# A change to a kernel

A Trainium2 kernel in raw Bass. Each change is traced through the code before it is run; then its result is given, and at the end why.

## The inputs

From the reference program:

~~~python
kernel_name = 'mk_vit_tower_d1_tok_img1024_r4_4554fd'
~~~

The reference program's inputs, by name, type and shape:

~~~text
x: float32 [16, 5, 128, 128]
L0_tok_W: float32 [320, 256]
L0_tok_gamma: float32 [256]
L0_attn_Wq: float32 [256, 1024]
L0_attn_Wk: float32 [256, 1024]
L0_attn_Wv: float32 [256, 1024]
L0_attn_Wg: float32 [256, 1024]
L0_attn_Wa: float32 [256, 16]
L0_attn_ba: float32 [16]
L0_attn_Wo: float32 [1024, 256]
L0_attn_gn_w: float32 [1024]
L0_attn_gn_b: float32 [1024]
L0_ffn_w_router: float32 [256, 8]
L0_ffn_w1: float32 [8, 256, 1024]
L0_ffn_b1: float32 [8, 1024]
L0_ffn_w2: float32 [8, 1024, 256]
L0_ffn_b2: float32 [8, 256]
~~~

## The kernel

This version passes the check below. Parts that the changes do not touch are left out, as marked.

~~~python
from collections import namedtuple
from contextlib import ExitStack
import numpy as np
import concourse.bass as bass
from concourse import mybir
F32 = mybir.dt.float32
F32R = mybir.dt.float32r
I32 = mybir.dt.int32
U32 = mybir.dt.uint32
ALU = mybir.AluOpType
ACT = mybir.ActivationFunctionType
AX = mybir.AxisListType
P = 128
B = 16
S = 256
NS = S // P
C, PATCH, SIDE = 5, 8, 128
FEAT = C * PATCH * PATCH
KT = FEAT // P
KREM = FEAT - KT * P
E = 256
EC = E // P
H, D = 16, 64
DI = H * D
NP = DI // P
X = 8
HID = 1024
HC = HID // P
TOPK = 2
T = B * S
NPR = B // 2
TP = 2 * NS
GC = NP // 2
RING = 4
EPS = 1e-5
BLK = 256
# ... lines 37 to 42 left out
HB = 4
# ... lines 44 to 52 left out
NUM, WT, EX = E, E + 1, E + 3
EW = E + 5
LW = S + P
SP2 = 2 * S
def vit_layer(nc, xT, w_tok, gamma, wq, wk, wv, wg, wa, ba, wo, gn_w, gn_b,
# ... lines 58 to 60 left out
    with ExitStack() as ctx:
        def sb(name, shape, dt=F32):
            return ctx.enter_context(nc.sbuf_tensor(name, shape, dt))
        def sem(name):
            return ctx.enter_context(nc.semaphore(name))
        h_d = nc.dram_tensor("h_scratch", (B, P, NS * E), F32).ap()
# ... lines 67 to 75 left out
        gammaB = sb("gammaB", [P, E])
# ... lines 77 to 81 left out
        gnwh = sb("gnwh", [P, NP])
        gnbh = sb("gnbh", [P, NP])
        with nc.sbuf_tensor("big_w", [P, 20480], F32) as big_w:
            pass
        big_r = sb("big_r", [P, 20480], F32R)
        wsp = [[big_r[:, (2 * i + j) * 2048:(2 * i + j + 1) * 2048].rearrange("p (k n) -> p k n", k=EC)
                for j in range(2)] for i in range(4)]
        wo_sp = [big_r[:, 16384 + j * 2048:16384 + (j + 1) * 2048].rearrange("p (k n) -> p k n", k=NP)
                 for j in range(2)]
# ... lines 91 to 108 stand in the diff
        w1_f = [big_f[:, i * 2048:(i + 1) * 2048] for i in range(2)]
        w2_f = [big_f[:, 4096 + i * 2048:4096 + (i + 1) * 2048] for i in range(2)]
        mid_f = sb("mid_f", [P, max(4096, 2 * BS * (EW + E) + NGEL * BLK)])
        v_sb = mid_f[:, 0:4096].rearrange("p (t n) -> p t n", t=TP)
        rows_f = [mid_f[:, i * BS * EW:(i + 1) * BS * EW].rearrange("p (s n) -> p s n", s=BS) for i in range(2)]
        gel = [mid_f[:, 2 * BS * EW + i * BLK:2 * BS * EW + (i + 1) * BLK] for i in range(NGEL)]
        yo = [mid_f[:, 2 * BS * EW + NGEL * BLK + i * BS * E:2 * BS * EW + NGEL * BLK + (i + 1) * BS * E].rearrange("p (s n) -> p s n", s=BS) for i in range(2)]
        q_s = [sb(f"q_s{i}", [P, SP2]) for i in range(2)]
        k_s = [sb(f"k_s{i}", [P, SP2]) for i in range(2)]
        tq = sb("tq", [P, SP2])
        dec_x = sb("dec_x", [P, RING * 2 * LW])
        rows_u = [x[:, :, :].rearrange("p k n -> p (k n)")[:, 0:BS * EW].rearrange("p (s n) -> p s n", s=BS) for x in (xt, wt)]
        spare = xt[:, :, :].rearrange("p k n -> p (k n)")
        dec = [dec_x[:, i * 2 * LW:(i + 1) * 2 * LW].rearrange("p (h n) -> p h n", h=2) for i in range(RING)]
        att = [sb(f"att{i}", [P, LW]) for i in range(2)]
        h1 = sb("h1", [P, NS, E])
        turned = sb("turned", [P, NS * E])
# ... lines 126 to 128 left out
        h2 = sb("h2", [P, TP, E])
# ... lines 130 to 145 left out
        gm = sb("gm", [P, GC, 2])
        gd = sb("gd", [P, GC, 2])
        gt = sb("gt", [P, GC, 2])
        gr = sb("gr", [P, GC, 2])
        gsc = sb("gsc", [P, GC, 2])
        gbi = sb("gbi", [P, GC, 2])
# ... lines 152 to 185 left out
        b2_sb = [room(256, E), tq[:, E:2 * E]]
# ... lines 187 to 218 left out
        tro = table(1616, NU)
        sel = table(1628, NU)
        padf = table(1640, X)
        padi = sb("padi", [P, X], I32)
        ecol = [table(1712 + i, 1) for i in range(2)]
        wpart = [table(1720 + BS * i, BS) for i in range(2 * TOPK)]
        wsel = [table(1736 + BS * i, BS) for i in range(2)]
        tok = [sb(f"tok{i}", [P, BS], U32) for i in range(2)]
# ... lines 227 to 233 stand in the diff
        v_ps v_done q_ps k_ps g_ps tq_done tk_done tg_done sq_done sk_done s_ps mult_done o_ps o_done gst_done
        gn1_ps gn_step gt2_done gn2_ps gv_done gr_done yn_done gate_done yh_done yl_done
        wo_ps hb_in h2a_done h2_done h2_out b_st b_ve b_rs b_xn x2_ps x2_done lg_ps lg_done top_done topi_done ntop_done
        tope_done trec_done wall_done idxf_done pick_done both_done rk_ps rank_done taken_done rsel_done
        slot_done tail_done scat0 scat1 scat2 scat3 late_out tb1_in tb_in wf_in0 wf_in1 wf_in2 wf_in3 w1_inx tb1
        tb pad_out
        row_in0 row_in1 w1_in0 w1_in1 w2_in0 w2_in1 b_in0 b_in1 xe_ps xe_hi xe_lo w1_hi w1_lo w2_hi w2_lo
        hid_ps gel_done gh_done gl_done y_half y_ps y_done ecol_done wk_done wsel_done y_w added
        """.split()
        M = {n: sem(n) for n in names}
        block = ctx.enter_context(nc.Block())
        def three(part_w, part_x):
            return [(part_w[0], part_x[0]), (part_w[0], part_x[1]), (part_w[1], part_x[0])]
        def f32(ap):
            return ap.bitcast(F32)
        def plain(eng):
            eng.sem_inc(M["passed"])
        def have(eng, name, n):
            if n > 0:
                eng.wait_ge(M[name], n)
        def pair(n):
            return 0 <= n < NPR
# ... lines 256 to 261 left out
                    Blk(2 * q + 1, 1, q, 2 * q + 1 - NF, 4 * q + 2, 4 * q, q - 1, q - 1))
        def four(r):
            n, b, p, w = LAST // 2 + 2 * r, NL + 2 * r, 2 * LAST + 6 * r, NL // 2 + 1
            j = LAST + 4 * r
            before = p - 2 if isinstance(r, int) and r == 0 else p - 1
            return (Blk(j, 0, n, b, p, before, w + r, w + 2 * r),
                    Blk(j + 1, 1, n, None, p + 2, p, w + 2 * r, w + 2 * r),
                    Blk(j + 2, 0, n + 1, b + 1, p + 3, p + 2, r + 1, w + 1 + 2 * r),
                    Blk(j + 3, 1, n + 1, None, p + 5, p + 3, w + 1 + 2 * r, w + 1 + 2 * r))
        ROUNDS = NU // 2
        SCAT = 16 * NS * TOPK
        EARLY = 5
        SPAN = range(-2, NPR)
        W_ATT = [wv, wq, wk, wg, wo]
        w_parts = [wsp[2], wsp[0], wsp[1], wsp[3], wo_sp]
        @block.sync
        def _(sp):
            sp.dma_start(wt[:, 0:KT, :], w_tok[0:KT * P, :].rearrange("(k p) n -> p k n", p=P)).then_inc(M["wt_in"], 16)
            sp.dma_start(wt[0:KREM, KT, :], w_tok[KT * P:FEAT, :]).then_inc(M["wt_in"], 16)
            def load_patches(n):
                have(sp, "tok_ps", n)
                image = xT[:, n * S:(n + 1) * S]
                sp.dma_start(xt[:, 0:KT, :], image[0:KT * P, :].rearrange("(k p) n -> p k n", p=P)).then_inc(M["xt_in"], 16)
                sp.dma_start(xt[0:KREM, KT, :], image[KT * P:FEAT, :]).then_inc(M["xt_in"], 16)
            def store_h(n):
                sp.wait_ge(M["s1_h"], NS * (n + 1))
# ... lines 288 to 318 left out
            def load_b2(e, par):
                sp.dma_start(b2_sb[par], b2[bass.ds(e, 1), :].broadcast_to([P, E])).then_inc(M[f"b_in{par}"], 16)
# ... lines 321 to 330 left out
            def first_constants():
                sp.wait_ge(M["tok_ps"], B)
# ... lines 333 to 347 left out
            for dst, src in ((gammaB[:, :], gamma.rearrange("(a n) -> a n", a=1).broadcast_to([P, E])),
# ... lines 349 to 369 left out
            def ahead(p, c, u):
                if c + 2 < NP:
                    load_decay(p, c + 2, u)
                elif pair(p + 1):
                    load_decay(p + 1, c + 2 - NP, u)
            for p in range(NPR):
                for c in range(NP):
                    if pair(p + 1):
# ... lines 378 to 384 left out
                    if c == 0 and pair(p + 1):
                        load_patches(2 * p + 3)
                    if c == 3 and pair(p + 2):
                        load_patches(2 * p + 4)
                    if c in (5, 6) and pair(p - 1):
# ... lines 390 to 408 left out
                have(sp, "wsel_done", j - 1)
                load_early_rows(r, j % 2)
                have(sp, "gel_done", HC * (j - 1))
                if j == 1:
                    sp.wait_ge(M["sk_done"], NP * NPR)
                load_b1(e, j % 2)
                have(sp, "y_done", YB * (j - 1))
                load_b2(e, j % 2)
# ... lines 417 to 423 stand in the diff
                if not (isinstance(k.b, int) and k.b < 2):
                    sp.wait_ge(M["w2_lo"], WQ * (k.b - 1))
                load_w2(e, w2_f[k.par], f"w2_in{k.par}")
            def rows_whole(k):
                e, r = expert(k.j), place(k.j)
                if isinstance(k.b, int) and k.b < 2:
                    sp.wait_ge(M["o_ps"], 2 * NP * NPR)
                sp.wait_ge(M["xe_ps"], EC * (k.j - 1))
                sp.wait_ge(M["wsel_done"], k.j - 1)
                load_rows(r, k.par)
                sp.wait_ge(M["gel_done"], HC * (k.j - 1))
                load_b1(e, k.par)
# ... lines 436 to 439 left out
            def load_whole(k, before):
                weights_whole(k)
                bias2(before)
                rows_whole(k)
# ... lines 444 to 451 left out
            def load_one(k):
                e, r = expert(k.j), place(k.j)
                sp.wait_ge(M["wsel_done"], k.j - 1)
                load_unit(r, 1)
                sp.wait_ge(M["w1_lo"], WQ * NL)
                sp.wait_ge(M["hid_ps"], HC * (k.j - 1))
                load_w1(e, w1_f[1], "w1_in1")
                sp.wait_ge(M["gel_done"], HC * (k.j - 1))
                load_b1(e, 1)
                sp.wait_ge(M["w2_lo"], WQ * NL)
                sp.wait_ge(M["y_ps"], k.j - 1)
# ... lines 463 to 471 stand in the diff
            def pad_list(e):
                at = sp.value_load(padi[0:1, e:e + 1], min_val=e * CAP, max_val=e * CAP + T)
                sp.dma_start(lists_d[bass.ds(at, BLK), :], pad_d).then_inc(M["pad_out"], 16)
            for j in range(1, NF):
                load_next_early(j)
                if j == 1:
                    sp.wait_ge(M["mult_done"], 2 * H * NPR)
                    sp.dma_start(then, then_d.broadcast_to(then.shape)).then_inc(M["tb_in"], 16)
# ... lines 480 to 483 left out
            rows_whole(whole(NF))
# ... lines 485 to 520 left out
        def _(pool):
# ... lines 522 to 536 left out
            def embed_rsqrt(n):
                v = rs1[:, :, :].rearrange("p j s -> p (j s)")
                pool.wait_ge(M["s1_ve"], n + 1)
                pool.tensor_tensor(v, v, mhalf[:, 0:2 * NS], ALU.pow).then_inc(M["s1_rs"], 1)
            def group_rsqrt(g):
                v = gr[:, :, :].rearrange("p c u -> p (c u)")
                pool.wait_ge(M["gv_done"], g + 1)
                pool.tensor_tensor(v, v, mhalf[:, 0:2 * GC], ALU.pow).then_inc(M["gr_done"], 1)
# ... lines 545 to 554 left out
            for p in SPAN:
                main, nxt, post, routed = pair(p), pair(p + 1), pair(p - 1), pair(p - 2)
                for c in range(NP):
                    q, d = (p, c + 1) if c + 1 < NP else (p + 1, 0)
                    if pair(q):
# ... lines 560 to 605 left out
            def two_rounds(r):
                for i, k in enumerate(four(r)):
# ... lines 608 to 611 left out
            add_rows(four(ROUNDS)[0], BS)
            add_rows(four(ROUNDS)[1], 1)
        @block.scalar
        def _(act):
            def keep_xnT(n):
                u = n % 2
                act.wait_ge(M["s1_tps"], n + 1)
                if u == 0:
# ... lines 620 to 625 stand in the diff
                act.activation(za[:, :], zb[:, :], ACT.Abs).then_inc(M["sp_abs"], 1)
                act.wait_ge(M["sp_abs"], p + 1)
                act.activation(za[:, :], za[:, :], ACT.Exp, scale=-1.0).then_inc(M["sp_e"], 1)
                act.wait_ge(M["sp_e"], p + 1)
                act.activation(za[:, :], za[:, :], ACT.Ln, bias=1.0).then_inc(M["sp_l"], 1)
            def xn_hi(p):
                act.wait_ge(M["s1_xnT"], 2 * (p + 1))
                have(act, "g_ps", NP * p)
                act.activation(xn_sp[0][:, :, :].rearrange("p k n -> p (k n)"), xs[:, :, :].rearrange("p k n -> p (k n)"), ACT.Copy).then_inc(M["xh_done"], 1)
            def scaled_h(n):
                act.wait_ge(M["s1_rs"], n + 1)
                act.wait_ge(M["s1_xn"], NS * (n + 1))
                for s in range(NS):
                    act.activation(h1[:, s, :], h1[:, s, :], ACT.Copy, scale=rs1[:, 0, s:s + 1]).then_inc(M["s1_h"], 1)
            def keep_cum(p):
                act.wait_ge(M["ct_ps"], p + 1)
                have(act, "cum_out", 96 * p)
                act.activation(cumT[:, :], bank[6][0:TP * H, 0:P], ACT.Copy).then_inc(M["ct_copied"], 1)
            def weight_hi(i):
                act.wait_ge(M[f"ws_in{i % 3}"], 16 * (i // 3 + 1))
                act.activation(w_parts[i][0].rearrange("p k n -> p (k n)"), stage_w[i % 3], ACT.Copy).then_inc(M["ws_hi"], 1)
# ... lines 647 to 654 left out
            def tanh_g(p, c):
                act.wait_ge(M["g_ps"], NP * p + c + 1)
                if p == 0 and c == GC:
# ... lines 658 to 660 left out
            def keep_v(p, i, source):
                t, n = i % TP, i // TP
                act.wait_ge(M["v_ps"], 2 * TP * p + i + 1)
                have(act, "o_ps", 2 * NP * (p - 1) + (2 * GC if n == 0 else 2 * NP))
                act.activation(v_sb[:, t, n * 512:(n + 1) * 512], bank[source][:, :], ACT.Copy).then_inc(M["v_done"], 1)
            def decay(p, c, u):
                n = 2 * NP * p + 2 * c + u
                act.wait_ge(M["causal"], 2 * (n + 1))
                act.wait_ge(M["ncum_done"], p + 1)
                for hh in range(2):
                    for s, cols in ((0, slice(0, S)), (1, slice(S, LW))):
                        d = dec[n % RING][:, hh, cols]
# ... lines 673 to 679 stand in the diff
                for i in range(2 * j, 2 * j + 2):
                    for u in range(2):
                        o = osb[:, GC * g + i, u * S:(u + 1) * S]
                        act.activation(o, o, ACT.Identity, scale=gsc[:, i, u:u + 1], bias=gbi[:, i, u:u + 1]).then_inc(M["yn_done"], 1)
# ... lines 684 to 690 stand in the diff
                act.wait_ge(M["s1_tps"], min(2 * (n // 2 + 3), B))
                source = 6 if n % 2 == 0 and n < B - 2 else 7
                act.activation(xn2T[:, :, :].rearrange("p k n -> p (k n)"), bank[source][:, :], ACT.Copy).then_inc(M["x2_done"], 1)
            def top_exp(n):
                p, u = n // 2, n % 2
                act.wait_ge(M["ntop_done"], n + 1)
                have(act, "wall_done", p)
                for t in range(NS * u, NS * u + NS):
                    act.activation(tope[:, t, :], top[:, t, :], ACT.Exp, bias=ntop[:, t, :],
                                   accum_out=tsum[:, t, :]).then_inc(M["tope_done"], 1)
            def x_early(j):
# ... lines 702 to 705 left out
                for k in range(EC):
                    act.wait_ge(M["xe_ps"], EC * j + k + 1)
                    act.activation(xe_u[j % 2][:, k, :], bank[k][:, 0:BLK], ACT.Copy).then_inc(M["xe_lo"], 1)
            def x_one(k):
                act.wait_ge(M["hid_ps"], HC * (k.j - 1))
                for i in range(EC):
                    act.wait_ge(M["xe_ps"], EC * k.j + i + 1)
                    act.activation(xe_u[1][:, i, 0:P], bank[i][:, 0:P], ACT.Copy).then_inc(M["xe_lo"], 1)
            def x_hi(k, b_par):
                for i in range(EC):
                    act.wait_ge(M["xe_ps"], EC * k.j + i + 1)
                    act.wait_ge(M["hid_ps"], HC * (k.j - 1))
                    act.activation(xe_sp[b_par][0][:, i, :], bank[i][:, 0:BLK], ACT.Copy).then_inc(M["xe_hi"], 1)
            def w_hi(name, parts, staged, m, n, used, count, q):
# ... lines 720 to 723 left out
                act.activation(parts[0].rearrange("p k n -> p (k n)")[:, cols], staged[:, cols], ACT.Copy).then_inc(M[f"{name}_hi"], 1)
# ... lines 725 to 741 left out
            def hidden_hi(k, c):
                act.wait_ge(M["gel_done"], HC * k.j + c + 1)
                act.wait_ge(M["y_half" if c < HC // 2 else "y_ps"], k.j)
                act.activation(g_sp[0][:, c, :], gel[c % NGEL], ACT.Copy).then_inc(M["gh_done"], 1)
            def last_step(p):
                main, nxt = pair(p), pair(p + 1)
# ... lines 748 to 768 left out
            def step(p, c):
                main, nxt, post, routed = pair(p), pair(p + 1), pair(p - 1), pair(p - 2)
# ... lines 771 to 791 left out
                    affined(p, 0, 0)
                if main:
                    tanh_k(p, c + 1)
                if c == 6 and post:
                    keep_x2(2 * p - 1)
                if main:
                    decay(p, c + 1, 1)
                    if c in (1, 2):
                        keep_v(p, c + 4, 0)
# ... lines 801 to 806 stand in the diff
                if c == 2 and post:
                    y_hi(p - 1, 1, 0)
                if c == 3 and nxt:
                    scaled_h(2 * p + 3)
                if c == 6 and nxt:
                    keep_cum(p + 1)
                if c == 6 and main:
                    affined(p, 0, 1)
                if main:
                    tanh_g(p, c + 1)
            def start(c):
                if c == 0:
                    weight_hi(0)
                if c == 2:
                    weight_hi(1)
                if c == 3:
# ... lines 823 to 828 stand in the diff
                start(c)
                step(-1, c)
            for p in range(NPR):
                for c in range(NP):
                    step(p, c)
            for c in range(1, 5):
                active_early(0, c)
            active_early(0, 5)
            affined(NPR - 1, 1, 0)
# ... lines 838 to 864 left out
            act.wait_ge(M["wo_ps"], 4 * NPR)
            x_hi(first, 0)
            for q in range(WQ):
                w_hi("w2", w2_sp[0], w2_f[0], "w2_in0", 1, "y_ps", 2, q)
            def whole_row(k, b_par, nxt):
                activated(k, 0)
                for c in range(HC):
# ... lines 872 to 876 left out
                    if c >= HC - WQ:
                        w_hi("w2", w2_sp[1 - b_par], w2_f[nxt.par], f"w2_in{nxt.par}", nxt.w2n, "y_ps", k.j, c - (HC - WQ))
# ... lines 879 to 890 left out
            def one_row(k, b_par, after):
                for c in range(HC):
# ... lines 893 to 895 left out
                    if after is not None and c >= HC - WQ:
                        w_hi("w2", w2_sp[b_par], w2_f[0], "w2_in0", after.w2n, "y_ps", k.j - 1, c - (HC - WQ))
# ... lines 898 to 917 left out
            one_row(u0, 1, None)
        @block.tensor
        def _(pe):
            pe.wait_ge(M["wt_in"], 32)
            pe.wait_ge(M["zeroed"], 2)
            def tokens(n):
                pe.wait_ge(M["xt_in"], 32 * (n + 1))
                if n % 2 == 0:
# ... lines 926 to 935 stand in the diff
                pe.wait_ge(M["s1_xn"], NS * (n + 1))
                for k in range(EC):
                    for s in range(NS):
                        mm = pe.transpose(bank[6][:, k * S + s * P:k * S + (s + 1) * P], xn1[:, s, k * P:(k + 1) * P], ident[:, :])
                mm.then_inc(M["s1_tps"], 1)
            def logits(p):
                pe.wait_ge(M["s1_xnT"], 2 * (p + 1))
                for t in range(TP):
                    for k in range(EC):
                        mm = pe.matmul(bank[6][:, t * H:(t + 1) * H], xs[:, k, t * P:(t + 1) * P], wa_sb[:, k, :],
                                       start=(k == 0), stop=(k == EC - 1))
                mm.then_inc(M["s1_aps"], 1)
            def cum(p):
                have(pe, "x2_done", 2 * p - 3)
                pe.wait_ge(M["sp_la"], p + 1)
                pe.matmul(bank[6][:, 0:TP * H], upper[:, :], la[:, :, :].rearrange("p t n -> p (t n)"), start=True, stop=False,
                          skip_group_check=True)
                pe.matmul(bank[6][:, 0:TP * H].rearrange("p (u s n) -> p u s n", u=2, s=NS)[:, :, 1, :], ones[:, :],
                          la[:, 0:TP:NS, :], start=False, stop=True, skip_group_check=True).then_inc(M["cum_ps"], 1)
# ... lines 955 to 958 left out
            def values(p, i, target, free, count):
# ... lines 960 to 962 left out
                for k in range(EC):
                    for j, (wp, xp) in enumerate(three(wsp[2], xn_sp)):
                        mm = pe.matmul(bank[target][:, :], xp[:, k, t * P:(t + 1) * P], wp[:, k, n * 512:(n + 1) * 512],
                                       start=(k == 0 and j == 0), stop=(k == EC - 1 and j == 2))
                mm.then_inc(M["v_ps"], 1)
            def project(target, w, c, m):
                for k in range(EC):
                    for j, (wp, xp) in enumerate(three(wsp[w], xn_sp)):
                        mm = pe.matmul(bank[target][:, :], wp[:, k, c * P:(c + 1) * P], xp[:, k, :],
                                       start=(k == 0 and j == 0), stop=(k == EC - 1 and j == 2))
                mm.then_inc(M[m], 1)
# ... lines 974 to 992 left out
            def scores(p, c, u):
# ... lines 994 to 997 left out
                q, k = (x[c % 2][:, u * S:(u + 1) * S] for x in (q_s, k_s))
                for hh in range(2):
                    r = slice(D * hh, D * hh + D)
                    pe.matmul(bank[4 + hh][:, 0:S], k[r, 0:P], q[r, :], start=True, stop=True)
                for hh in range(2):
                    r = slice(D * hh, D * hh + D)
                    pe.matmul(bank[4 + hh][:, S:LW], k[r, P:S], q[r, P:S], start=True, stop=True).then_inc(M["s_ps"], 1)
            def weighted(p, c, u):
# ... lines 1006 to 1009 left out
                pe.wait_ge(M["v_done"], 2 * TP * p + (0 if c < GC else TP) + NS * (u + 1))
                for hh in range(2):
                    h = 2 * c + hh
                    pe.wait_ge(M["mult_done"], n + hh + 1)
                    pe.matmul(bank[3][D * hh:D * hh + D, u * S:(u + 1) * S], v_sb[:, NS * u, h * D:(h + 1) * D], att[hh][:, 0:S],
                              start=True, stop=False)
                for hh in range(2):
                    h = 2 * c + hh
                    mm = pe.matmul(bank[3][D * hh:D * hh + D, u * S + P:(u + 1) * S], v_sb[:, NS * u + 1, h * D:(h + 1) * D], att[hh][:, S:LW],
                                   start=False, stop=True)
                mm.then_inc(M["o_ps"], 1)
            def gn_mean(p, g, free, count):
                n = 2 * p + g
                have(pe, free, count)
                pe.wait_ge(M["gst_done"], GC * (n + 1))
                pe.matmul(bank[7][:, 0:2 * GC], half[:, :], gst[:, GC * g:GC * g + GC, :, 1], start=True, stop=True).then_inc(M["gn1_ps"], 1)
            def gn_var(p, g):
                n = 2 * p + g
                pe.wait_ge(M["gt2_done"], n + 1)
                pe.matmul(bank[7][:, 0:2 * GC], half[:, :], gt[:, :, :].rearrange("p c u -> p (c u)"), start=True, stop=True).then_inc(M["gn2_ps"], 1)
            def out_proj(p, g, u, target, free, count):
                if p == 0 and g == 0 and u == 0:
                    pe.wait_ge(M["ws_lo"], 5)
                have(pe, free, count)
# ... lines 1034 to 1040 stand in the diff
                mm.then_inc(M["wo_ps"], 1)
            def turn2(n, free, count, target=7):
                u = n % 2
                have(pe, free, count)
                pe.wait_ge(M["b_xn"], NS * (n + 1))
                for k in range(EC):
                    for s in range(NS):
                        mm = pe.transpose(bank[target][:, k * S + s * P:k * S + (s + 1) * P], xn2[:, NS * u + s, k * P:(k + 1) * P], ident[:, :])
                mm.then_inc(M["x2_ps"], 1)
            def route(n):
                pe.wait_ge(M["x2_done"], n + 1)
                have(pe, "gv_done", n + 3 if n % 2 == 0 and n < B - 2 else 0)
                for s in range(NS):
                    for k in range(EC):
                        mm = pe.matmul(bank[7][:, s * X:(s + 1) * X], xn2T[:, k, s * P:(s + 1) * P], wr_sb[:, k, :],
                                       start=(k == 0), stop=(k == EC - 1))
                mm.then_inc(M["lg_ps"], 1)
            def ranks(p, free, count):
# ... lines 1059 to 1061 left out
                pe.matmul(bank[7][:, 0:TP * X], strict[:, :], seen, start=True, stop=False, skip_group_check=True)
                for t in range(1, TP + 1):
                    mm = pe.matmul(bank[7][:, t * X:(TP + 1) * X], ones[:, :], seen[:, 0:(TP + 1 - t) * X], start=False, stop=(t == TP),
                                   skip_group_check=True)
                mm.then_inc(M["rk_ps"], 1)
            def turn_rows(k, rows, pieces):
                pe.wait_ge(M[f"row_in{k.par}"], 16 * (k.n + 1))
                have(pe, "xe_lo", EC * k.j) if isinstance(k.j, int) else pe.wait_ge(M["xe_lo"], EC * k.j)
                for i in range(EC):
                    for s in range(pieces):
                        mm = pe.transpose(bank[i][:, s * P:(s + 1) * P], rows[:, s, i * P:(i + 1) * P], ident[:, :])
                    mm.then_inc(M["xe_ps"], 1)
# ... lines 1074 to 1082 left out
            def early1(j, c):
# ... lines 1084 to 1095 left out
                for i in range(EC):
                    mm = pe.matmul(bank[hbank[c % HB]][:, 0:BLK], w[:, i, c * P:(c + 1) * P], xe_u[j % 2][:, i, :],
                                   start=(i == 0), stop=(i == EC - 1))
                mm.then_inc(M["hid_ps"], 1)
            def early2(j, c):
# ... lines 1101 to 1106 left out
                for s in range(BS):
                    mm = pe.matmul(bank[6][:, s * E:(s + 1) * E], gel_u[c][:, s * P:(s + 1) * P], w[:, c, :],
                                   start=(c == 0 and s == 0), stop=(c == HC - 1), skip_group_check=True)
                if c == HC // 2 - 1:
                    mm.then_inc(M["y_half"], 1)
                if c == HC - 1:
                    mm.then_inc(M["y_ps"], 1)
            def last_step(p):
                main, nxt = pair(p), pair(p + 1)
# ... lines 1116 to 1125 left out
                if pair(p + 2):
# ... lines 1127 to 1144 left out
            def step(p, c):
                main, nxt, post, routed = pair(p), pair(p + 1), pair(p - 1), pair(p - 2)
# ... lines 1147 to 1270 left out
            def layer1(k, b_par, chunks):
# ... lines 1272 to 1274 left out
                for c in chunks:
                    hidden_free(k, c)
                    for i in range(EC):
                        for j, (wp, xp) in enumerate(three(w1_sp[b_par], xe_sp[b_par])):
                            mm = pe.matmul(bank[hbank[c % HB]][:, 0:BLK], wp[:, i, c * P:(c + 1) * P], xp[:, i, :],
                                           start=(i == 0 and j == 0), stop=(i == EC - 1 and j == 2))
                    mm.then_inc(M["hid_ps"], 1)
            def layer2(k, b_par, chunks):
# ... lines 1283 to 1285 left out
                for c in chunks:
                    pe.wait_ge(M["gl_done"], HC * k.b + c + 1)
                    for s in range(BS):
                        for j, (wp, gp) in enumerate(three(w2_sp[b_par], g_sp)):
                            mm = pe.matmul(bank[6][:, s * E:(s + 1) * E], gp[:, c, s * P:(s + 1) * P], wp[:, c, :],
                                           start=(c == 0 and s == 0 and j == 0), stop=(c == HC - 1 and j == 2),
                                           skip_group_check=True)
                mm.then_inc(M["y_half" if c < HC - 1 else "y_ps"], 1)
            def one1(k, chunks):
# ... lines 1295 to 1298 left out
                for c in chunks:
                    hidden_free(k, c)
                    for i in range(EC):
                        mm = pe.matmul(bank[hbank[c % HB]][:, 0:P], w[:, i, c * P:(c + 1) * P], xe_u[1][:, i, 0:P],
                                       start=(i == 0), stop=(i == EC - 1))
                    mm.then_inc(M["hid_ps"], 1)
            def one2(k, chunks):
# ... lines 1306 to 1309 left out
                for c in chunks:
                    pe.wait_ge(M["gel_done"], HC * k.j + c + 1)
                    mm = pe.matmul(bank[6][:, 0:E], gel_1[c], w[:, c, :], start=(c == 0), stop=(c == HC - 1))
                mm.then_inc(M["y_half" if c < HC - 1 else "y_ps"], 1)
# ... lines 1314 to 1361 left out
        def _(dve):
            def embed(n):
                dve.wait_ge(M["tok_ps"], n + 1)
                have(dve, "h_out", 16 * n)
                rows = bank[6][:, :].rearrange("p (s n) -> p s n", s=NS)
                dve.bn_stats(st1[:, :, :].rearrange("p s k -> p (s k)"), rows.rearrange("p s n -> p n s")).then_inc(M["s1_st"], 1)
                dve.wait_ge(M["s1_st"], n + 1)
                for s in range(NS):
                    dve.scalar_tensor_tensor(out=h1[:, s, :], in0=rows[:, s, :], scalar=st1[:, s, 1:2], in1=gammaB[:, :],
                                             op0=ALU.subtract, op1=ALU.mult).then_inc(M["s1_u"], 1)
                have(dve, "s1_h", NS * n)
                dve.tensor_scalar(rs1[:, 0, :], st1[:, :, 2], 1.0 / E, EPS, ALU.mult, ALU.add).then_inc(M["s1_v0"], 1)
                dve.wait_ge(M["s1_v0"], n + 1)
                dve.tensor_scalar(eps0[:, :], rs1[:, 0, :], EPS, None, ALU.mult).then_inc(M["s1_v1"], 1)
                dve.wait_ge(M["s1_u"], NS * (n + 1))
                dve.bn_stats(st1u[:, :, :].rearrange("p s k -> p (s k)"), h1[:, :, :].rearrange("p s n -> p n s")).then_inc(M["s1_st2"], 1)
                dve.wait_ge(M["s1_st2"], n + 1)
                dve.wait_ge(M["s1_v1"], n + 1)
                dve.scalar_tensor_tensor(out=rs1[:, 1, :], in0=st1u[:, :, 2], scalar=1.0 / E, in1=eps0[:, :],
                                         op0=ALU.mult, op1=ALU.add).then_inc(M["s1_ve"], 1)
            def embed_norm(n):
                dve.wait_ge(M["s1_rs"], n + 1)
                have(dve, "s1_tps", n)
                have(dve, "lg_ps", 2 * (n // 2 - 2))
# ... lines 1386 to 1391 stand in the diff
                dve.tensor_tensor(zb[:, :].rearrange("p (t n) -> p t n", t=TP), bank[6][:, 0:TP * H].rearrange("p (t n) -> p t n", t=TP),
                                  baB[:, :].rearrange("p (a n) -> p a n", a=1).broadcast_to([P, TP, H]), ALU.add).then_inc(M["s1_z"], 1)
                dve.wait_ge(M["s1_z"], p + 1)
                dve.tensor_scalar(zm[:, :], zb[:, :], 0.0, None, ALU.max).then_inc(M["sp_m"], 1)
            def log_decay(p):
                dve.wait_ge(M["sp_l"], p + 1)
                dve.wait_ge(M["sp_m"], p + 1)
                have(dve, "cum_ps", p)
                dve.scalar_tensor_tensor(out=la[:, :, :].rearrange("p t n -> p (t n)"), in0=zm[:, :], scalar=-1.0,
                                         in1=za[:, :], op0=ALU.mult, op1=ALU.subtract).then_inc(M["sp_la"], 1)
# ... lines 1402 to 1408 left out
            def xn_lo(p):
                dve.wait_ge(M["xh_done"], p + 1)
                dve.tensor_tensor(xn_sp[1][:, :, :].rearrange("p k n -> p (k n)"), xs[:, :, :].rearrange("p k n -> p (k n)"),
                                  f32(xn_sp[0][:, :, :].rearrange("p k n -> p (k n)")), ALU.subtract).then_inc(M["xl_done"], 1)
            def weight_lo(i):
                dve.wait_ge(M["ws_hi"], i + 1)
                dve.tensor_tensor(w_parts[i][1].rearrange("p k n -> p (k n)"), stage_w[i % 3],
                                  f32(w_parts[i][0].rearrange("p k n -> p (k n)")), ALU.subtract).then_inc(M["ws_lo"], 1)
# ... lines 1417 to 1435 left out
            def head_stats(p, c):
                dve.wait_ge(M["o_done"], NP * p + c + 1)
                dve.bn_stats(gst[:, c, :, :].rearrange("p u k -> p (u k)"), osb[:, c, :].rearrange("p (u n) -> p n u", u=2)).then_inc(M["gst_done"], 1)
            def spread(p, g):
                n = 2 * p + g
                cs = slice(GC * g, GC * g + GC)
                dve.wait_ge(M["gn1_ps"], n + 1)
                dve.tensor_copy(gm[:, :, :].rearrange("p c u -> p (c u)"), bank[7][:, 0:2 * GC]).then_inc(M["gn_step"], 1)
                dve.wait_ge(M["gn_step"], 6 * n + 1)
                dve.wait_ge(M["gst_done"], GC * (n + 1))
                dve.tensor_tensor(gd[:, :, :], gst[:, cs, :, 1], gm[:, :, :], ALU.subtract).then_inc(M["gn_step"], 1)
# ... lines 1447 to 1450 left out
                dve.scalar_tensor_tensor(out=gt[:, :, :], in0=gst[:, cs, :, 2], scalar=1.0 / S, in1=gt[:, :, :],
                                         op0=ALU.mult, op1=ALU.add).then_inc(M["gt2_done"], 1)
            def affine(n):
                dve.wait_ge(M["gn2_ps"], n + 1)
                dve.tensor_scalar(gr[:, :, :].rearrange("p c u -> p (c u)"), bank[7][:, 0:2 * GC], 16 * EPS, None, ALU.add).then_inc(M["gv_done"], 1)
            def affine_steps(p, g):
                n = 2 * p + g
                w, b = (x[:, GC * g:GC * g + GC].rearrange("p (c a) -> p c a", a=1).broadcast_to([P, GC, 2]) for x in (gnwh, gnbh))
                dve.wait_ge(M["gr_done"], n + 1)
                have(dve, "yn_done", 4 * GC * p if g == 0 else 4 * GC * p + 2 * GC)
# ... lines 1461 to 1463 left out
                dve.wait_ge(M["gn_step"], 6 * n + 5)
                dve.tensor_tensor(gbi[:, :, :], b, gd[:, :, :], ALU.subtract).then_inc(M["gn_step"], 1)
            def gated(p, g, j):
                cs = slice(GC * g + 2 * j, GC * g + 2 * j + 2)
                dve.wait_ge(M["yn_done"], 4 * GC * p + 2 * GC * g + 4 * (j + 1))
                dve.wait_ge(M["tg_done"], NP * p + GC * g + 2 * j + 2)
                dve.scalar_tensor_tensor(out=osb[:, cs, :], in0=tg[:, cs, :], scalar=1.0, in1=osb[:, cs, :],
                                         op0=ALU.add, op1=ALU.mult).then_inc(M["gate_done"], 1)
# ... lines 1472 to 1478 stand in the diff
                h = h2[:, NS * u:NS * u + NS, :].rearrange("p s n -> p (s n)")
                dve.tensor_tensor(h, bank[((7, 3) if p < NPR - 1 else (6, 7))[u]][:, :], h, ALU.add).then_inc(M["h2a_done"], 1)
            def residual(n):
                p, u = n // 2, n % 2
                dve.wait_ge(M["wo_ps"], 4 * p + 3 + u)
                dve.wait_ge(M["h2a_done"], n + 1)
                rows = h2[:, NS * u:NS * u + NS, :]
                h = rows.rearrange("p s n -> p (s n)")
# ... lines 1487 to 1490 left out
                dve.tensor_scalar(rs[:, u, :], st[:, u, :, 2], 1.0 / E, EPS, ALU.mult, ALU.add).then_inc(M["b_ve"], 1)
            def normed(n):
# ... lines 1493 to 1496 left out
                for s in range(NS):
                    dve.tensor_scalar(xn2[:, NS * u + s, 0:E], h2[:, NS * u + s, :], st[:, u, s, 1:2], rs[:, u, s:s + 1], ALU.subtract, ALU.mult).then_inc(M["b_xn"], 1)
# ... lines 1499 to 1565 left out
            def first_tables():
# ... lines 1567 to 1584 left out
                t1(dve.tensor_tensor(f_1, nb1, cb1, ALU.subtract))
                t1(dve.tensor_scalar(f_1, f_1, float(N1), 0.0, ALU.add, ALU.max))
                dve.tensor_tensor(f_1, f_1, nb1, ALU.min).then_inc(M["tb1"], 1)
            def last_tables():
# ... lines 1589 to 1605 left out
                tb(dve.tensor_tensor(w_2, fx[:, 1:X + 1], fo[:, 0:X], ALU.subtract))
# ... lines 1607 to 1614 left out
                tb(dve.tensor_tensor(w_o, fo[:, 1:X + 1], fo[:, 0:X], ALU.subtract))
# ... lines 1616 to 1643 left out
            def keep_y(k, pieces):
# ... lines 1645 to 1647 left out
                dve.tensor_tensor(yo[k.par][:, 0:pieces, :], bank[6][:, 0:pieces * E].rearrange("p (s n) -> p s n", s=pieces),
                                  b2_sb[k.par].rearrange("p (a n) -> p a n", a=1).broadcast_to([P, pieces, E]), ALU.add).then_inc(M["y_done"], 1)
            def w_lo(name, parts, staged, b, q):
                dve.wait_ge(M[f"{name}_hi"], WQ * b + q + 1)
                cols = slice(q * 2048 // WQ, (q + 1) * 2048 // WQ)
                hi, lo = (part.rearrange("p k n -> p (k n)")[:, cols] for part in parts)
                dve.tensor_tensor(lo, staged[:, cols], f32(hi), ALU.subtract).then_inc(M[f"{name}_lo"], 1)
            def x_lo(k, b_par):
                for i in range(EC):
                    dve.wait_ge(M["xe_hi"], EC * k.b + i + 1)
                    dve.tensor_tensor(xe_sp[b_par][1][:, i, :], bank[i][:, 0:BLK], f32(xe_sp[b_par][0][:, i, :]), ALU.subtract).then_inc(M["xe_lo"], 1)
            def hidden_lo(k, c):
                dve.wait_ge(M["gh_done"], HC * k.b + c + 1)
                dve.tensor_tensor(g_sp[1][:, c, :], gel[c % NGEL], f32(g_sp[0][:, c, :]), ALU.subtract).then_inc(M["gl_done"], 1)
            def last_step(p):
                main, nxt, post = pair(p), pair(p + 1), pair(p - 1)
# ... lines 1664 to 1686 left out
            def step(p, c):
                main, nxt, post, routed = pair(p), pair(p + 1), pair(p - 1), pair(p - 2)
# ... lines 1689 to 1735 left out
                        affine(2 * p - 1)
                    if nxt:
                        embed(2 * p + 2)
                    if p == NPR - 1:
                        first_tables()
                if c == 1:
                    if post:
                        gated(p - 1, 1, 0)
# ... lines 1744 to 1749 stand in the diff
                    if nxt:
                        embed(2 * p + 3)
                if c == 3:
                    if nxt:
                        embed_norm(2 * p + 3)
                    if post:
                        y_lo(p - 1, 1, 1)
                if c == 4 and nxt:
                    decay_logits(p + 1)
                if c == 5:
                    if main:
# ... lines 1761 to 1766 stand in the diff
            dve.memset(xt[KREM:P, KT, :], 0.0).then_inc(M["zeroed"], 1)
# ... lines 1768 to 1773 stand in the diff
            dve.wait_ge(M["g_in"], 16 * 7)
            dve.tensor_scalar(gnwh[:, :], gnw[:, :], 0.5, None, ALU.mult).then_inc(M["gnh"], 1)
            dve.tensor_scalar(gnbh[:, :], gnb[:, :], 0.5, None, ALU.mult).then_inc(M["gnh"], 1)
            dve.wait_ge(M["gnh"], 3)
            for p in range(NPR):
                for c in range(NP):
                    step(p, c)
            p = NPR - 1
# ... lines 1782 to 1818 left out
            for q in range(WQ):
                w_lo("w2", w2_sp[0], w2_f[0], 0, q)
            def whole_row(k, b_par, before, nxt):
                for c in range(HC):
# ... lines 1823 to 1825 left out
                    if c >= HC - WQ:
                        w_lo("w2", w2_sp[1 - b_par], w2_f[nxt.par], k.b + 1, c - (HC - WQ))
# ... lines 1828 to 1842 left out
            def one_row(k, b_par, before, after):
                keep_y(before, BS)
                row_tails(k, rows_f[1], 1)
                if after is not None:
                    x_lo(after, b_par)
                    for q in range(WQ):
                        w_lo("w2", w2_sp[b_par], w2_f[0], after.b, q)
# ... lines 1850 to 1903 left out
def kernel(**inputs):
# ... lines 1905 to 1911 left out
    out = nc.dram_tensor("out_0", (B, S, E), F32, kind="ExternalOutput").ap()
# ... lines 1913 to 1915 left out
~~~

## The check

Each version is built for the chip and then run in the instruction-level simulator with its race detector on. The run must end, and the outputs must be finite and agree with the reference within bounds. A version can fail by a data race, a semaphore race, a deadlock, NaN or inf, wrong values, a read of memory that it has not written, or a refusal by the build. The simulator fills memory that was never written with NaN and refuses most reads of bytes that still belong to an earlier tile.

## Change 1, to the kernel above

~~~diff
--- before.py
+++ after.py
@@ -91,18 +91,26 @@
         def parts(first, size, chunks):
             return [big_r[:, f:f + size].rearrange("p (k n) -> p k n", k=chunks) for f in first]
         ys = [sb(f"y_sp{j}", [P, 2048], F32R) for j in range(2)]
-        y_sp = [y[:, :].rearrange("p (k n) -> p k n", k=GC) for y in ys]
+        y_hi_sp = ys[1][:, :].rearrange("p (k n) -> p k n", k=GC)
         w1_sp = [parts((0, 2048), 2048, EC), parts((10240, 14336), 2048, EC)]
-        w2_sp = [parts((4096, 6144), 2048, HC), [y[:, :].rearrange("p (k n) -> p k n", k=HC) for y in ys]]
+        w2_sp = [parts((4096, 6144), 2048, HC), [y[:, :].rearrange("p (k n) -> p k n", k=HC) for y in (ys[1], ys[0])]]
         g_sp = parts((8192, 12288), HC * BLK, HC)
         xe_sp = [parts((f, f + 512), EC * BLK, EC) for f in (16384, 17408)]
         wf = [[big_w[:, a:a + 2048] for a in ab]
               for ab in ((8192, 10240), (4096, 6144), (12288, 14336), (10240, 8192))]
         w1_x = big_w[:, 18432:20480]
         xn_sp = [sb(f"xn_sp{j}", [P, EC, SP2], F32R) for j in range(2)]
+        with nc.sbuf_tensor("xt_lo", [P, KT + 1, S], F32R) as xt_lo:
+            pass
         xt = sb("xt", [P, KT + 1, S])
+        with nc.sbuf_tensor("wt_lo", [P, KT + 1, E], F32R) as wt_lo:
+            pass
         wt = sb("wt", [P, KT + 1, E])
+        xt_hi, wt_hi = (ys[0][:, i * (KT + 1) * S:(i + 1) * (KT + 1) * S].rearrange("p (k n) -> p k n", k=KT + 1) for i in range(2))
+        with nc.sbuf_tensor("big_lo", [P, 8192], F32R) as big_lo:
+            pass
         big_f = sb("big_f", [P, 8192])
+        olo = big_lo[:, 4096:8192].rearrange("p (k n) -> p k n", k=NP)
         stage_w = [big_f[:, i:i + 2048] for i in (0, 2048, 6144)]
         tg = big_f[:, 0:4096].rearrange("p (k n) -> p k n", k=NP)
         osb = big_f[:, 4096:8192].rearrange("p (k n) -> p k n", k=NP)
@@ -227,7 +235,7 @@
         bank = [ctx.enter_context(nc.psum_tensor(f"bank{i}", [P, 512], F32)) for i in range(8)]
         names = """
         passed mh_done zeroed c_in c_sum ws_in0 ws_in1 ws_in2 ws_hi ws_lo wt_in g_in
-        xt_in tok_ps s1_st s1_u s1_v0 s1_v1 s1_st2 s1_ve s1_rs s1_h s1_xn
+        xt_in xth_done xtl_done wth_done wtl_done tok_ps s1_st s1_u s1_v0 s1_v1 s1_st2 s1_ve s1_rs s1_h s1_xn
         s1_tps s1_xnT s1_aps s1_z h_out sp_abs sp_e sp_l sp_m sp_la gnh
         xh_done xl_done cum_ps cc_done ncum_done ct_ps ct_copied cum_out
         dec_in0 dec_in1 dec_in2 dec_in3 causal exp_done
@@ -417,7 +425,7 @@
             def weights_whole(k):
                 e = expert(k.j)
                 if isinstance(k.b, int) and k.b < 2:
-                    sp.wait_ge(M["yl_done"], 4 * NPR - 2 + 2 * k.b)
+                    sp.wait_ge(M["wo_ps"], 4 * NPR - 2 + 2 * k.b)
                 else:
                     sp.wait_ge(M["w1_lo"], WQ * (k.b - 1))
                 load_w1(e, w1_f[k.par], f"w1_in{k.par}")
@@ -463,9 +471,9 @@
                 load_w2(e, w2_f[1], "w2_in1")
             def load_pair(one, nxt, after, parity):
                 load_one(one)
-                rows_whole(nxt)
                 weights2_ahead(nxt)
                 bias2(one)
+                rows_whole(nxt)
                 if after is not None:
                     weights1_ahead(after, parity)
                 bias2(nxt)
@@ -620,6 +628,14 @@
                     have(act, "xl_done", n // 2)
                     have(act, "s1_aps", n // 2)
                 act.activation(xs[:, :, u * S:(u + 1) * S], bank[6][:, :].rearrange("p (k n) -> p k n", k=EC), ACT.Copy).then_inc(M["s1_xnT"], 1)
+            def patches_hi(n):
+                act.wait_ge(M["xt_in"], 32 * (n + 1))
+                act.wait_ge(M["tok_ps"], n)
+                act.activation(xt_hi, xt[:, :, :], ACT.Copy).then_inc(M["xth_done"], 1)
+            def token_weights_hi():
+                act.wait_ge(M["wt_in"], 32)
+                act.wait_ge(M["zeroed"], 2)
+                act.activation(wt_hi, wt[:, :, :], ACT.Copy).then_inc(M["wth_done"], 1)
             def softplus(p):
                 act.wait_ge(M["s1_z"], p + 1)
                 have(act, "sp_la", p)
@@ -673,7 +689,7 @@
                         act.activation(d, d, ACT.Exp, bias=ncum[p % 2][:, NS * u + s, 2 * c + hh:2 * c + hh + 1]).then_inc(M["exp_done"], 1)
             def keep_o(p, c):
                 act.wait_ge(M["o_ps"], 2 * NP * p + 2 * c + 2)
-                have(act, "yl_done", 4 * (p - 1) + c // 2 + 1)
+                have(act, "wo_ps", 4 * (p - 1) + 2 * (c // GC) + 2)
                 act.activation(osb[:, c, :], bank[3][:, :], ACT.Copy).then_inc(M["o_done"], 1)
             def affined(p, g, j):
                 act.wait_ge(M["gn_step"], 6 * (2 * p + g + 1))
@@ -684,7 +700,7 @@
             def y_hi(p, g, j):
                 act.wait_ge(M["gate_done"], 4 * p + 2 * g + j + 1)
                 have(act, "wo_ps", 2 * (2 * p + g))
-                act.activation(y_sp[0][:, 2 * j:2 * j + 2, :], osb[:, GC * g + 2 * j:GC * g + 2 * j + 2, :], ACT.Copy).then_inc(M["yh_done"], 1)
+                act.activation(y_hi_sp[:, 2 * j:2 * j + 2, :], osb[:, GC * g + 2 * j:GC * g + 2 * j + 2, :], ACT.Copy).then_inc(M["yh_done"], 1)
             def keep_x2(n):
                 act.wait_ge(M["x2_ps"], n + 1)
                 have(act, "lg_ps", n)
@@ -801,6 +817,10 @@
                 if c == 0 and routed:
                     top_exp(2 * p - 4)
                     top_exp(2 * p - 3)
+                if c == 1 and main and nxt:
+                    patches_hi(2 * p + 3)
+                if c == 5 and main and pair(p + 2):
+                    patches_hi(2 * p + 4)
                 if c == 1 and nxt:
                     keep_xnT(2 * p + 2)
                     scaled_h(2 * p + 2)
@@ -823,6 +843,8 @@
                     weight_hi(2)
                 if c == 5:
                     weight_hi(3)
+                    token_weights_hi()
+                    patches_hi(2)
                 if c == 6:
                     weight_hi(4)
             for c in range(NP):
@@ -926,10 +948,19 @@
                     have(pe, "ct_copied", n // 2)
                 else:
                     pe.wait_ge(M["s1_xnT"], n)
-                for s in range(NS):
-                    for k in range(KT + 1):
-                        mm = pe.matmul(bank[6][:, s * E:(s + 1) * E], xt[:, k, s * P:(s + 1) * P], wt[:, k, :],
-                                       start=(s == 0 and k == 0), stop=(k == KT), skip_group_check=True)
+                if n < 2:
+                    for s in range(NS):
+                        for k in range(KT + 1):
+                            mm = pe.matmul(bank[6][:, s * E:(s + 1) * E], xt[:, k, s * P:(s + 1) * P], wt[:, k, :],
+                                           start=(s == 0 and k == 0), stop=(k == KT), skip_group_check=True)
+                else:
+                    pe.wait_ge(M["xtl_done"], n - 1)
+                    pe.wait_ge(M["wtl_done"], 1)
+                    for s in range(NS):
+                        for k in range(KT + 1):
+                            for j, (wp, xp) in enumerate(three((wt_hi, wt_lo), (xt_hi, xt_lo))):
+                                mm = pe.matmul(bank[6][:, s * E:(s + 1) * E], xp[:, k, s * P:(s + 1) * P], wp[:, k, :],
+                                               start=(s == 0 and k == 0 and j == 0), stop=(k == KT and j == 2), skip_group_check=True)
                 mm.then_inc(M["tok_ps"], 1)
             def turn(n):
                 pe.wait_ge(M["s1_u"], NS * (n + 1))
@@ -1034,7 +1065,7 @@
                 pe.wait_ge(M["yl_done"], 4 * p + 2 * g + 2)
                 for j in range(GC):
                     for s in range(NS):
-                        for q, (wp, yp) in enumerate(three(wo_sp, y_sp)):
+                        for q, (wp, yp) in enumerate(three(wo_sp, (y_hi_sp, olo[:, GC * g:GC * g + GC, :]))):
                             mm = pe.matmul(bank[target][:, s * E:(s + 1) * E], yp[:, j, u * S + s * P:u * S + (s + 1) * P], wp[:, GC * g + j, :],
                                            start=(j == 0 and s == 0 and q == 0), stop=(j == GC - 1 and q == 2),
                                            skip_group_check=True)
@@ -1386,6 +1417,13 @@
                 for s in range(NS):
                     dve.tensor_scalar(xn1[:, s, :], h1[:, s, :], st1u[:, s, 1:2], rs1[:, 1, s:s + 1],
                                       ALU.subtract, ALU.mult).then_inc(M["s1_xn"], 1)
+            def patches_lo(n):
+                dve.wait_ge(M["xth_done"], n - 1)
+                dve.tensor_tensor(xt_lo[:, :, :], xt[:, :, :], f32(xt_hi), ALU.subtract).then_inc(M["xtl_done"], 1)
+            def token_weights_lo():
+                dve.wait_ge(M["wth_done"], 1)
+                dve.wait_ge(M["tok_ps"], 2)
+                dve.tensor_tensor(wt_lo[:, :, :], wt[:, :, :], f32(wt_hi), ALU.subtract).then_inc(M["wtl_done"], 1)
             def decay_logits(p):
                 dve.wait_ge(M["s1_aps"], p + 1)
                 have(dve, "sp_abs", p)
@@ -1472,7 +1510,7 @@
             def y_lo(p, g, j):
                 cs = slice(GC * g + 2 * j, GC * g + 2 * j + 2)
                 dve.wait_ge(M["yh_done"], 4 * p + 2 * g + j + 1)
-                dve.tensor_tensor(y_sp[1][:, 2 * j:2 * j + 2, :], osb[:, cs, :], f32(y_sp[0][:, 2 * j:2 * j + 2, :]), ALU.subtract).then_inc(M["yl_done"], 1)
+                dve.tensor_tensor(olo[:, cs, :], osb[:, cs, :], f32(y_hi_sp[:, 2 * j:2 * j + 2, :]), ALU.subtract).then_inc(M["yl_done"], 1)
             def first_half(p, u):
                 dve.wait_ge(M["wo_ps"], 4 * p + u + 1)
                 dve.wait_ge(M["hb_in"], 16 * (p + 1))
@@ -1744,6 +1782,8 @@
                     if routed:
                         keep_ranks(p - 2)
                         weigh(p - 2)
+                    if main and nxt:
+                        patches_lo(2 * p + 3)
                 if c == 2:
                     if post:
                         gated(p - 1, 1, 1)
@@ -1761,6 +1801,8 @@
                         affine(2 * p)
                     if nxt:
                         log_decay(p + 1)
+                    if main and pair(p + 2):
+                        patches_lo(2 * p + 4)
                 if c == 6 and main:
                     gated(p, 0, 0)
             dve.memset(wt[KREM:P, KT, :], 0.0).then_inc(M["zeroed"], 1)
@@ -1768,6 +1810,9 @@
             dve.memset(taken[:, :], 0.0).then_inc(M["gnh"], 1)
             dve.wait_ge(M["c_in"], 64)
             for c in range(NP):
+                if c == 6:
+                    token_weights_lo()
+                    patches_lo(2)
                 if c in (1, 3, 4, 6, 7):
                     weight_lo({1: 0, 3: 1, 4: 2, 6: 3, 7: 4}[c])
                 step(-1, c)
~~~

### Trace

1. Hunks in diff order.
 - Layout: `y_sp` becomes `y_hi_sp` on `ys[1]`; `w2_sp[1]` becomes (`ys[1]`, `ys[0]`). New names `xt_lo`, `wt_lo`, `big_lo`, `olo`, `xt_hi`, `wt_hi`.
 - Four semaphores: `xth_done xtl_done wth_done wtl_done`.
 - `weights_whole`: `yl_done` becomes `wo_ps`.
 - `load_pair`: `rows_whole(nxt)` moves behind `bias2(one)`.
 - Scalar: `patches_hi`, `token_weights_hi`; `keep_o` waits on `wo_ps`; `y_hi` writes `ys[1]`; calls at c=1, c=5 and in `start(5)`.
 - Tensor: `tokens(n)` for n>=2 uses three split products in bank 6; `out_proj` reads `olo`.
 - Vector: `patches_lo`, `token_weights_lo`; `y_lo` writes `olo`; calls at c=1, c=5 and startup c=6.

2. Layout. KT = 320//128 = 2, KREM = 64, so one patch image is 3*256 = 768 columns. `xt_hi` is `ys[0]` 0:768 and `wt_hi` 768:1536, inside 2048. `xt_lo` is allocated and released just before `xt`, with the same shape and element size, so both names cover the same bytes, as `big_w`/`big_r` do. `big_lo` and `big_f` are both 8192 columns, so `olo` is exactly `osb`. No net space is added. Every `lo` is therefore computed in place.

3. Is the in-place subtract legal? `tensor_tensor(xt_lo, xt, f32(xt_hi))` has identical output and in0 patterns, both from partition 0. The overlap that the Trainium skill's VectorE page warns of is a partial one in a two-port copy mode; `tensor_tensor` has no such mode and nothing is shifted. All are SBUF operands, and the split matmul takes F32R on both sides, like `project`. The output is [128,256] fp32 in half of bank 6, within one bank.

4. Startup. Tokens 0 and 1 use raw `xt`, `wt`. `token_weights_lo` destroys `wt`; it waits `wth_done` >= 1 and `tok_ps` >= 2, so both raw readers are finished. `patches_hi(2)` waits `xt_in` >= 96 and `tok_ps` >= 2. `patches_lo(2)` waits `xth_done` >= 1. `tokens(2)` waits `xtl_done` >= 1 and `wtl_done` >= 1. Counts match: n=2 is the first increment, so n-1 is right.

5. Are the 64 unused partitions of chunk 2 ever unwritten? `zeroed` covers `xt` and `wt`; ACT waits `zeroed` >= 2 in `token_weights_hi` before `patches_hi(2)`. After that, 0 - 0 = 0 is written back in place. For `patches_hi(3)`, those bytes were last written by `patches_lo(2)`; its `tok_ps` >= 3 follows `tokens(2)`, which waited `xtl_done` >= 1. Closed.

6. Middle trip, p=3. sp at c=0 loads image 9 after `tok_ps` >= 9, so `tokens(8)` has read `xt_lo`. ACT c=1 `patches_hi(9)` waits `xt_in` >= 320 and `tok_ps` >= 9, freeing `xt_hi`. DVE c=1 `patches_lo(9)` waits `xth_done` >= 8; image 2 is 1, so image 9 is 8. `tokens(9)` waits `xtl_done` >= 8. At c=5, image 10 follows with 9. The last is image 15: p=6, c=1, `xtl_done` 14, and `tokens(15)` waits 14. The image-16 call is cut off by `pair(p + 2)` at p=6. Image 14 comes at p=5, c=5. All 2..15 are covered once, in order on both engines.

7. Can ACT stall at c=1 on a load that needs ACT later? `load_patches(9)` sits at c=0 of the sp loop, ahead of what the same c prints after it. `scaled_h(8)` stands after `patches_hi(9)` on ACT, so a `store_h(8)` before that load on sp would be a cycle. Lines 378 to 384, behind the printed `if pair(p + 1):`, are left out, so this stays unproven. `scaled_h(8)` is scheduled at c=1, which gives no printed reason for a store at c=0. The same holds for the unseen startup place of `load_patches(2)`, which at ACT `start(5)` must not need `weight_hi(4)` or `keep_cum(0)`.

8. DVE c=1 waits ACT `patches_hi`. ACT's earlier decay waits use `causal`, whose producer is not printed. Its own patch waits are the DMA and `tokens(2p+2)`, whose low part is DVE work of step p-1, c=5 (at p=0, of the startup, c=6). No backward edge is printed.

9. First products in bank 6: `start` holds only at s=0, k=0, j=0. The Trainium skill's PSUM page says the clear covers the bank's bits, so the s=1 half first overwrites and then adds. The final `mm` alone raises `tok_ps`, and matmuls finish in program order.

10. `ys[1]` for the gated rows: `y_hi(p,g,j)` waits `wo_ps` >= 2*(2p+g), every earlier `out_proj`. `y_lo` reads it after `yh_done`. `olo` group g is written after `yh_done`, so the ACT read of `osb` is past. `out_proj` waits `yl_done` >= 4p+2g+2 and takes `olo[:, GC*g:GC*g+GC]`, the right four chunks.

11. `keep_o(p,c)` overwrites those bytes. For p=1, c=0..3 it waits `wo_ps` >= 2, both halves of group 0; for c=4..7, `wo_ps` >= 4. That orders PE's reads, and through them the DVE write. At p=0 the counts are -2 and 0, which `have` skips.

12. Does the later wait deadlock? For group 0, `first_half` reads bank 3 for u=1 when p < 7; since `weighted` also lives in bank 3, `out_proj(p-1,0,1)` plausibly precedes `weighted(p,0)` on PE. For group 1, `y_lo(p-1,1,1)` is DVE c=3 of step p, and `keep_x2(2p-1)` at ACT c=6 needs the residual after `out_proj(p-1,1,1)`. The new wait starts at `keep_o(p,4)`, which itself needs `weighted(p,4,1)`. A cycle needs `out_proj(p-1,1,1)` after `weighted(p,5)` on PE. PE's step body is left out; the printed places point to c=3 or 4, before that.

13. Tail overlays. `weights_whole` with b=0 waits `wo_ps` >= 30 and loads `w1_f[0]` (`tg` 0:2048) and `w2_f[0]` (4096:6144, `osb` group 0). 30 means `out_proj(7,0,1)` is done, the last reader of `olo` group 0. b=1 waits 32 and takes 6144:8192, group 1. The old `yl_done` would have been too early now; this wait matches. `tg` readers precede through `gate_done`, `yh_done`, `yl_done`.

14. `w2_sp[1]`: the high half now lands on `ys[1]`, the last `y_hi_sp` reader being under `wo_ps` 32, which ACT waits before `x_hi(first, 0)`. The low half on `ys[0]` follows the `w2_hi` count, after `tokens(15)`. The reuse of `xt`, `wt` as `rows_u` falls after token work; the printed `tok_ps` >= B in `first_constants` marks that end.

15. `load_pair`: `rows_whole(nxt)` waits `xe_ps`, `wsel_done`, `gel_done` for counts up to nxt.j - 1. It still precedes `weights1_ahead(after)` and `bias2(nxt)`. `bias2` and `weights2_ahead` bodies are left out; that what they wait on does not depend on nxt's rows is not shown. Per-buffer semaphores keep counts unmixed.

16. Weighing. No race, unwritten read or wrong index appears in the printed lines. The riskiest new access is the in-place `wt_lo`/`xt_lo` write, closed by `dve.wait_ge(M["tok_ps"], 2)` and `xth_done`. The remaining doubt is a cycle through left-out sp or PE order (steps 7 and 12), possible but without printed support. The forecast is a pass, with a deadlock as the main alternative.

Verdict before the run: it passes the check (chance of passing: 73 in 100).

### Result

The version read memory that it had not written, or went out of bounds.

~~~text
RuntimeError: Attempt to read data for sbuf tensor xt (id: 27) accessed memory that's potentially conflicting with
  - xt_lo (line 103, 
~~~

## Trying a fix

The message, cut after "line 103,", refuses a read through `xt` of bytes still owned by `xt_lo`. Step 5 followed the values of the 64 unused partitions of chunk 2, not their owner. `patches_lo(2)` writes all of `xt_lo`. The next image's DMA rewrites `xt[:, 0:KT, :]` and `xt[0:KREM, KT, :]`, never `xt[KREM:P, KT, :]`. `patches_hi(3)` then reads `xt[:, :, :]`; the added full-range activation is the fault, and `patches_lo(3)` would repeat it. A repair must read only reloaded bytes from image 3 on, yet keep zeros for the products. Splitting both functions does this: image 2 covers all rows of chunk 2, later ones 0:KREM, so the zeros persist in `xt_hi` and `xt_lo`. Re-zeroing `xt` would need further waits. `wt` is split once, and `osb` is rewritten in full.

~~~diff
--- before.py
+++ after.py
@@ -632,5 +632,7 @@
                 act.wait_ge(M["xt_in"], 32 * (n + 1))
                 act.wait_ge(M["tok_ps"], n)
-                act.activation(xt_hi, xt[:, :, :], ACT.Copy).then_inc(M["xth_done"], 1)
+                rows = P if n == 2 else KREM
+                act.activation(xt_hi[:, 0:KT, :], xt[:, 0:KT, :], ACT.Copy).then_inc(M["xth_done"], 1)
+                act.activation(xt_hi[0:rows, KT, :], xt[0:rows, KT, :], ACT.Copy).then_inc(M["xth_done"], 1)
             def token_weights_hi():
                 act.wait_ge(M["wt_in"], 32)
@@ -955,5 +957,5 @@
                                            start=(s == 0 and k == 0), stop=(k == KT), skip_group_check=True)
                 else:
-                    pe.wait_ge(M["xtl_done"], n - 1)
+                    pe.wait_ge(M["xtl_done"], 2 * (n - 1))
                     pe.wait_ge(M["wtl_done"], 1)
                     for s in range(NS):
@@ -1419,6 +1421,8 @@
                                       ALU.subtract, ALU.mult).then_inc(M["s1_xn"], 1)
             def patches_lo(n):
-                dve.wait_ge(M["xth_done"], n - 1)
-                dve.tensor_tensor(xt_lo[:, :, :], xt[:, :, :], f32(xt_hi), ALU.subtract).then_inc(M["xtl_done"], 1)
+                rows = P if n == 2 else KREM
+                dve.wait_ge(M["xth_done"], 2 * (n - 1))
+                dve.tensor_tensor(xt_lo[:, 0:KT, :], xt[:, 0:KT, :], f32(xt_hi[:, 0:KT, :]), ALU.subtract).then_inc(M["xtl_done"], 1)
+                dve.tensor_tensor(xt_lo[0:rows, KT, :], xt[0:rows, KT, :], f32(xt_hi[0:rows, KT, :]), ALU.subtract).then_inc(M["xtl_done"], 1)
             def token_weights_lo():
                 dve.wait_ge(M["wth_done"], 1)
~~~

Every later read through `xt` now covers only bytes that its DMA rewrote, while the products read the unused rows under `xt_hi` and `xt_lo`, written at image 2. Both semaphores rise by 2 per image, and both waits become 2 * (n - 1), reaching 28 for image 15. No space is added. The remaining risk is a fault the stop at image 3 hid: an order cycle in left-out lines, or another read of overlaid bytes in the tail. A pass is more likely. Chance of passing: 77 in 100.

The patched version passed the check.

The run confirms that the refused read is gone and that the check finds no fault behind it; the patched version was not run on a chip. The patch only quiets the check, since the same values reach the products. It keeps the whole change, at the price of a second instruction in each split. "Every later read through `xt`" holds for the splits; `rows_u` and `spare` also view `xt`, and their use is largely left out. "The stop at image 3" is inferred. "A repair must read only reloaded bytes" is too strict: the unused rows could also be read under the name that last wrote them, `xt_lo`, or be zeroed again through `xt`.

## Why change 1 failed

The deciding rule is that the simulator refuses most reads of bytes last written under another tensor's name, this activation's read among them. It comes from the message and the stated check. Before the change no second name lay over `xt`, so the rows zeroed once stayed with it through every load.

The bytes were right already: 0 - 0 wrote zero, and `tok_ps` and `xth_done` order the accesses. By the code only the checker objects, so the repair satisfies its ownership rule rather than changing a value.

The trace in hindsight. Step 5 went wrong. It found the exact place, "those bytes were last written by `patches_lo(2)`", and closed it because "0 - 0 = 0 is written back in place". It tested value and order, and assumed that bytes written as `xt_lo` may be read as `xt`.

Step 2 is true: the two names do cover the same bytes. The trace did not go on from there to ask which name each later read uses. The deadlock doubts of steps 7 and 12 concern waits whose order the patched version keeps, and it passed. Step 16 repeated the error: it called the in-place `xt_lo` write closed by `tok_ps` and `xth_done`, but those settle order, not which tensor the bytes belong to, and the refused read can be found in the printed lines.

To carry over. When a change writes a result in place through a second tensor name over a reused buffer, compare the region written under that name with the region the next load rewrites under the first, and see whether the rest is read under the first name again. Padding set once at the start is a part that such a load does not bring back.
